# LayerNorm statistics steps and output-projection buffering in the software-pipelined AdaLN attention kernel

A Trainium2 kernel in Tile, reviewed for correctness before it was run.

## The reference

~~~python
import numpy as np
import jax
import jax.numpy as jnp
def _softmax(x, axis=-1):
    return jax.nn.softmax(x, axis=axis)
def _gelu(x):
    return jax.nn.gelu(x, approximate=True)
def _silu(x):
    return jax.nn.silu(x)
def _sigmoid(x):
    return jax.nn.sigmoid(x)
def _layernorm(x, axis=-1, eps=1e-05):
    m = jnp.mean(x, axis=axis, keepdims=True)
    v = jnp.var(x, axis=axis, keepdims=True)
    return (x - m) / jnp.sqrt(v + eps)
def _scatter_add(tgt, idx, src, axis=0):
    return tgt.at[idx].add(src)
def _segment_sum(src, seg, n):
    return jax.ops.segment_sum(src, seg, n)
kernel_name = 'mk_adaln_d1_jaxref_r4_dd0465'
def setup_inputs(seed: int=0):
    np.random.seed(seed)
    _w = jnp.asarray
    def _L0_attn_setup():
        import jax, jax.numpy as jnp
        import numpy as np
        D_MODEL = 256
        NUM_HEADS = 16
        D_HEAD = D_MODEL // NUM_HEADS
        LN_EPS = 1e-05
        def apply_rope(x):
            L = x.shape[2]
            inv_freq = 1.0 / 10000.0 ** (jnp.arange(0, D_HEAD, 2, dtype=jnp.float32) / D_HEAD)
            freqs = jnp.arange(L, dtype=jnp.float32)[:, None] * inv_freq[None, :]
            sin = jnp.sin(freqs)[None, None]
            cos = jnp.cos(freqs)[None, None]
            x1 = x[..., ::2]
            x2 = x[..., 1::2]
            rot = jnp.stack([x1 * cos - x2 * sin, x1 * sin + x2 * cos], axis=-1)
            return rot.reshape(x.shape)
        key = jax.random.key(seed)
        ks = jax.random.split(key, 10)
        B, L = (4, 512)
        s = 1.0 / np.sqrt(D_MODEL)
        inp = {'x': jax.random.normal(ks[0], (B, L, D_MODEL), dtype=jnp.float32), 'ln_gamma': jnp.ones((D_MODEL,), jnp.float32), 'ln_beta': jnp.zeros((D_MODEL,), jnp.float32), 'Wq': jax.random.normal(ks[1], (D_MODEL, D_MODEL), jnp.float32) * s, 'bq': jnp.zeros((D_MODEL,), jnp.float32), 'Wk': jax.random.normal(ks[2], (D_MODEL, D_MODEL), jnp.float32) * s, 'bk': jnp.zeros((D_MODEL,), jnp.float32), 'Wv': jax.random.normal(ks[3], (D_MODEL, D_MODEL), jnp.float32) * s, 'bv': jnp.zeros((D_MODEL,), jnp.float32), 'Wo': jax.random.normal(ks[4], (D_MODEL, D_MODEL), jnp.float32) * s, 'bo': jnp.zeros((D_MODEL,), jnp.float32)}
        return inp
    _L0_attn_in = _L0_attn_setup()
    def _L0_ffn_setup():
        import jax, jax.numpy as jnp
        import numpy as np
        S, B, D, E, C, FF = (512, 4, 256, 8, 512, 1024)
        N = S * B
        key = jax.random.key(seed)
        ks = jax.random.split(key, 7)
        return {'hidden_states': jax.random.normal(ks[0], (S, B, D), dtype=jnp.float32), 'combine_weights': jax.random.uniform(ks[1], (N, E), dtype=jnp.float32), 'top_idx': jax.random.randint(ks[2], (C, E), 0, N, dtype=jnp.int64), 'W1': jax.random.normal(ks[3], (E, D, FF), dtype=jnp.float32) * (1.0 / np.sqrt(D)), 'b1': jnp.zeros((E, FF), dtype=jnp.float32), 'W2': jax.random.normal(ks[4], (E, FF, D), dtype=jnp.float32) * (1.0 / np.sqrt(FF)), 'b2': jnp.zeros((E, D), dtype=jnp.float32)}
    _L0_ffn_in = _L0_ffn_setup()
    _L0_c = _w((lambda *s: np.random.randn(*s).astype(np.float32) * 0.05)(16, 256))
    _L0_wmod = _w((lambda *s: np.random.randn(*s).astype(np.float32) * 0.05)(256, 6 * 256) * 256 ** (-0.5))
    _d = {'L0_attn_x': _L0_attn_in['x'], 'L0_attn_ln_gamma': _L0_attn_in['ln_gamma'], 'L0_attn_ln_beta': _L0_attn_in['ln_beta'], 'L0_attn_Wq': _L0_attn_in['Wq'], 'L0_attn_bq': _L0_attn_in['bq'], 'L0_attn_Wk': _L0_attn_in['Wk'], 'L0_attn_bk': _L0_attn_in['bk'], 'L0_attn_Wv': _L0_attn_in['Wv'], 'L0_attn_bv': _L0_attn_in['bv'], 'L0_attn_Wo': _L0_attn_in['Wo'], 'L0_attn_bo': _L0_attn_in['bo'], 'L0_ffn_combine_weights': _L0_ffn_in['combine_weights'], 'L0_ffn_top_idx': _L0_ffn_in['top_idx'], 'L0_ffn_W1': _L0_ffn_in['W1'], 'L0_ffn_b1': _L0_ffn_in['b1'], 'L0_ffn_W2': _L0_ffn_in['W2'], 'L0_ffn_b2': _L0_ffn_in['b2'], 'L0_c': _L0_c, 'L0_wmod': _L0_wmod}
    _x0 = _d['L0_attn_x']
    _d['L0_attn_x'] = jax.random.normal(jax.random.fold_in(jax.random.key(seed), 1), (16, 1024, 256), dtype=_x0.dtype)
    del _x0
    return _d
def reference(L0_attn_x, L0_attn_ln_gamma, L0_attn_ln_beta, L0_attn_Wq, L0_attn_bq, L0_attn_Wk, L0_attn_bk, L0_attn_Wv, L0_attn_bv, L0_attn_Wo, L0_attn_bo, L0_ffn_combine_weights, L0_ffn_top_idx, L0_ffn_W1, L0_ffn_b1, L0_ffn_W2, L0_ffn_b2, L0_c, L0_wmod):
    def _L0_attn_ref(x, ln_gamma, ln_beta, Wq, bq, Wk, bk, Wv, bv, Wo, bo):
        import jax, jax.numpy as jnp
        import numpy as np
        D_MODEL = 256
        NUM_HEADS = 16
        D_HEAD = D_MODEL // NUM_HEADS
        LN_EPS = 1e-05
        def apply_rope(x):
            L = x.shape[2]
            inv_freq = 1.0 / 10000.0 ** (jnp.arange(0, D_HEAD, 2, dtype=jnp.float32) / D_HEAD)
            freqs = jnp.arange(L, dtype=jnp.float32)[:, None] * inv_freq[None, :]
            sin = jnp.sin(freqs)[None, None]
            cos = jnp.cos(freqs)[None, None]
            x1 = x[..., ::2]
            x2 = x[..., 1::2]
            rot = jnp.stack([x1 * cos - x2 * sin, x1 * sin + x2 * cos], axis=-1)
            return rot.reshape(x.shape)
        B, L, _ = x.shape
        mu = jnp.mean(x, axis=-1, keepdims=True)
        var = jnp.mean(jnp.square(x - mu), axis=-1, keepdims=True)
        xn = (x - mu) * jax.lax.rsqrt(var + LN_EPS) * ln_gamma + ln_beta
        def heads(t):
            return t.reshape(B, L, NUM_HEADS, D_HEAD).transpose(0, 2, 1, 3)
        q = heads(xn @ Wq + bq)
        k = heads(xn @ Wk + bk)
        v = heads(xn @ Wv + bv)
        q = apply_rope(q)
        k = apply_rope(k)
        scores = jnp.einsum('bhid,bhjd->bhij', q, k) / jnp.sqrt(jnp.float32(D_HEAD))
        mask = jnp.tril(jnp.ones((L, L), jnp.float32))[None, None]
        scores = scores * mask + (1.0 - mask) * -1000000000.0
        probs = jax.nn.softmax(scores, axis=-1)
        out = jnp.einsum('bhij,bhjd->bhid', probs, v)
        out = out.transpose(0, 2, 1, 3).reshape(B, L, D_MODEL)
        out = out @ Wo + bo
        return x + out
    def _L0_ffn_ref(hidden_states, combine_weights, top_idx, W1, b1, W2, b2):
        import jax, jax.numpy as jnp
        import numpy as np
        S, B, D, E, C, FF = (512, 4, 256, 8, 512, 1024)
        N = S * B
        s, b, d = hidden_states.shape
        x = hidden_states.reshape(-1, d)
        tok = top_idx.T
        gathered = x[tok]
        h = jax.nn.gelu(jnp.einsum('ecd,edf->ecf', gathered, W1) + b1[:, None, :])
        out_e = jnp.einsum('ecf,efd->ecd', h, W2) + b2[:, None, :]
        e_ids = jnp.arange(tok.shape[0])[:, None]
        w = combine_weights[tok, e_ids]
        weighted = (out_e * w[..., None]).reshape(-1, d)
        out = jnp.zeros_like(x).at[tok.reshape(-1)].add(weighted)
        return out.reshape(s, b, d)
    x = L0_attn_x
    mod = (_silu(L0_c) @ L0_wmod).reshape(L0_c.shape[0], 6, 1, -1)
    sa, ca, ga, sb, cb, gb = (mod[:, 0], mod[:, 1], mod[:, 2], mod[:, 3], mod[:, 4], mod[:, 5])
    ga = (2 * (ga >= 0) - 1) * jnp.maximum(jnp.abs(ga), 0.25)
    gb = (2 * (gb >= 0) - 1) * jnp.maximum(jnp.abs(gb), 0.25)
    h = _layernorm(x, axis=-1) * (1 + ca) + sa
    x = x + ga * _L0_attn_ref(h, L0_attn_ln_gamma, L0_attn_ln_beta, L0_attn_Wq, L0_attn_bq, L0_attn_Wk, L0_attn_bk, L0_attn_Wv, L0_attn_bv, L0_attn_Wo, L0_attn_bo)
    h = _layernorm(x, axis=-1) * (1 + cb) + sb
    x = x + gb * _L0_ffn_ref(h, L0_ffn_combine_weights, L0_ffn_top_idx, L0_ffn_W1, L0_ffn_b1, L0_ffn_W2, L0_ffn_b2)
    return x
_drawn_inputs = setup_inputs
def setup_inputs(seed=0):
    import zlib
    import numpy as np
    out = dict(_drawn_inputs(seed))
    spreads = {'L0_attn_ln_gamma': (1.0, 0.6),
     'L0_attn_ln_beta': (0.0, 0.322),
     'L0_attn_bq': (0.0, 0.8),
     'L0_attn_bk': (0.0, 0.8),
     'L0_attn_bv': (0.0, 0.325),
     'L0_attn_bo': (0.0, 0.341),
     'L0_ffn_b1': (0.0, 0.8),
     'L0_ffn_b2': (0.0, 0.8)}
    factors = {}
    for name, (base, spread) in spreads.items():
        noise = np.random.default_rng([zlib.crc32(name.encode()), seed]).standard_normal(out[name].shape)
        drawn = base * np.exp(spread * noise) if base else spread * noise
        out[name] = jnp.asarray(drawn.astype(out[name].dtype))
    for name, factor in factors.items():
        out[name] = (out[name] * factor).astype(out[name].dtype)
    return out
~~~

## The kernel before

This version deadlocked:

~~~text
DeadlockException: Deadlock detected!
Tile x_4_3628 (needed by I-3629, InstDMACopy from kernel.py::199) is waiting for a slot of tag 'x' of pool 'two' (bufs=4); all of that tag's slots are held by x_0_299, x_1_521, x_2_525, x_3_2018.
Tile mod_4_3630 (needed by I-3631, InstDMACopy from kernel.py::201) is waiting for a slot of tag 'mod' of pool 'two' (bufs=4); all of that tag's slots are held by mod_0_301, mod_1_523, mod_2_527, mod_3_2020.
Tile pn_0_1_1_3293 (needed by I-3294, InstMatmult from kernel.py::469) is waiting for a slot of tag 'misc' of pool 'ps_1' (bufs=1); all of that tag's slots are held by pn_0_1_0_3287.
Tile onT_0_1_3286 (needed by I-3292, InstTensorCopy from kernel.py::470) is waiting for a slot of tag 'onT' of pool 'wk' (bufs=1); all of that tag's slots are held by onT_0_0_3141.
If the tiles on a line above must be live at the same time, raise bufs= for their tag or give some of them another tag.
  line 756, in kernel: r = run_bass_kernel_spmd(build(arrays), [arrays], core_ids=[0])
  line 750, in build: with tile.TileContext(nc) as tc:
~~~

~~~python
from contextlib import ExitStack
import numpy as np
import concourse.bass as bass
import concourse.tile as tile
from concourse import mybir
from concourse.bass import ts
from concourse.masks import make_identity
from concourse._compat import with_exitstack
F32 = mybir.dt.float32
BF16 = mybir.dt.bfloat16
F32R = mybir.dt.float32r
I32 = mybir.dt.int32
AF = mybir.ActivationFunctionType
ALU = mybir.AluOpType
AX = mybir.AxisListType
P = 128
EPS = 1e-5
ET = mybir.EngineType
ORDERED = {ET.PE, ET.DVE, ET.Activation, ET.Pool}
NEG = -1e30
@with_exitstack
def adaln_block_kernel(
    ctx: ExitStack,
    tc: tile.TileContext,
    x: bass.AP,
    ln_gamma: bass.AP,
    ln_beta: bass.AP,
    Wq: bass.AP,
    bq: bass.AP,
    Wk: bass.AP,
    bk: bass.AP,
    Wv: bass.AP,
    bv: bass.AP,
    Wo: bass.AP,
    bo: bass.AP,
    combine: bass.AP,
    top_idx: bass.AP,
    W1: bass.AP,
    b1: bass.AP,
    W2: bass.AP,
    b2: bass.AP,
    cT: bass.AP,
    wmod: bass.AP,
    rope_cos: bass.AP,
    rope_sin: bass.AP,
    out: bass.AP,
):
    nc = tc.nc
    B, L, D = x.shape
    H = 16
    DH = D // H
    KC = D // P
    NT = L // P
    GH = 4
    NG = H // GH
    W = 32
    QC = 512
    NC = L // QC
    TC = QC // P
    scale = 1.0 / float(np.sqrt(DH))
    const = ctx.enter_context(tc.tile_pool(name="const", bufs=1))
    dram = ctx.enter_context(tc.tile_pool(name="dram", bufs=1, space=bass.MemoryType.DRAM))
    ident = const.tile([P, P], F32, name="ident")
    make_identity(nc, ident)
    eps = const.tile([P, NT], F32, name="eps")
    nc.vector.memset(eps, EPS)
    mhalf = const.tile([P, NT], F32, name="mhalf")
    nc.vector.memset(mhalf, -0.5)
    mod_a = dram.tile([B, 3 * D], F32, name="mod_a")
    mod_b = dram.tile([B, 3 * D], F32, name="mod_b")
    with tc.tile_pool(name="mod", bufs=1) as mp, tc.tile_pool(
        name="mod_ps", bufs=2, space=bass.MemoryType.PSUM
    ) as mps:
        c_sb = mp.tile([P, KC, B], F32, name="c_sb")
        nc.sync.dma_start(out=c_sb, in_=cT.rearrange("(k p) b -> p k b", p=P))
        wm = mp.tile([P, KC, 6 * D], F32, name="wm")
        nc.sync.dma_start(out=wm, in_=wmod.rearrange("(k p) n -> p k n", p=P))
        sg = mp.tile([P, KC, B], F32, name="sg")
        nc.scalar.activation(sg, c_sb, AF.Sigmoid)
        nc.vector.tensor_mul(sg, sg, c_sb)
        mod = mp.tile([B, 6 * D], F32, name="mod")
        for n in range(6 * D // 512):
            ps = mps.tile([B, 512], F32, name="ps")
            for k in range(KC):
                nc.tensor.matmul(
                    ps, lhsT=sg[:, k, :], rhs=wm[:, k, ts(n, 512)], start=(k == 0), stop=(k == KC - 1)
                )
            nc.scalar.copy(mod[:, ts(n, 512)], ps)
        for half, dst in ((0, mod_a), (1, mod_b)):
            o = half * 3 * D
            m3 = mod[:, o : o + 3 * D]
            sc, g = m3[:, D : 2 * D], m3[:, 2 * D : 3 * D]
            nc.vector.tensor_scalar_add(sc, sc, 1.0)
            sign = mp.tile([B, D], F32, name="sign")
            nc.vector.tensor_scalar(sign, g, 0.0, 2.0, ALU.is_ge, ALU.mult)
            nc.vector.tensor_scalar_add(sign, sign, -1.0)
            mag = mp.tile([B, D], F32, name="mag")
            nc.vector.tensor_mul(mag, g, sign)
            nc.vector.tensor_scalar_max(mag, mag, 0.25)
            nc.vector.tensor_mul(g, mag, sign)
            nc.sync.dma_start(out=dst[:, :], in_=m3)
    VW = DH + 1
    HD = DH // 2
    blocks = [(c, j) for c in range(NC) for j in range((c + 1) * TC)]
    NS = len(blocks)
    mid = TC
    MAX_BLOCKS = (
        [(i, 0) for i in range(TC - 1, -1, -1)]
        + [(i, 0) for i in range(TC, NT)]
        + [(i, 1) for i in range(NT - 1, TC - 1, -1)]
    )
    with ExitStack() as actx:
        wts = actx.enter_context(tc.tile_pool(name="wts", bufs=1))
        ps_s = actx.enter_context(tc.tile_pool(name="ps_s", bufs=3, space=bass.MemoryType.PSUM))
        ps_1 = actx.enter_context(tc.tile_pool(name="ps_1", bufs=1, space=bass.MemoryType.PSUM))
        wqk = wts.tile([P, KC, 2, 2, P], F32, name="wqk")
        bcol = wts.tile([P, 2, 2], F32, name="bcol")
        wv_sb = wts.tile([P, KC, D], F32, name="wv_sb")
        wo_sb = wts.tile([P, KC, D], F32, name="wo_sb")
        for dst, src in ((wv_sb, Wv), (wo_sb, Wo)):
            nc.sync.dma_start(out=dst, in_=src.rearrange("(k p) n -> p k n", p=P))
        bo_bc = wts.tile([P, D], F32, name="bo_bc")
        nc.sync.dma_start(out=bo_bc, in_=bo.partition_broadcast(P))
        bvc = wts.tile([P, KC], F32, name="bvc")
        nc.sync.dma_start(out=bvc, in_=bv.rearrange("(k p) -> p k", p=P))
        gam = wts.tile([P, KC], F32, name="gam")
        nc.sync.dma_start(out=gam, in_=ln_gamma)
        bet = wts.tile([P, KC], F32, name="bet")
        nc.sync.dma_start(out=bet, in_=ln_beta)
        cosT = wts.tile([P, L], F32, name="cosT")
        sinT = wts.tile([P, L], F32, name="sinT")
        with tc.tile_pool(name="tab", bufs=1) as tb:
            for n, (wsrc, bsrc) in enumerate(((Wq, bq), (Wk, bk))):
                raw = tb.tile([P, KC, D], F32, name=f"raw{n}", tag=f"raw{n}")
                nc.sync.dma_start(out=raw, in_=wsrc.rearrange("(k p) n -> p k n", p=P))
                for e in range(2):
                    nc.vector.tensor_copy(wqk[:, :, n, e, :], raw[:, :, e::2])
                nc.sync.dma_start(out=bcol[:, n, :], in_=bsrc.rearrange("(p e) -> p e", e=2))
            for dst, src, nm, o in ((cosT, rope_cos, "cos", 0), (sinT, rope_sin, "sin", 1)):
                tab = tb.tile([P, NT, DH], F32, name=f"tab_{nm}", tag=f"tab_{nm}")
                nc.sync.dma_start(out=tab, in_=src)
                for c in range(NC):
                    wide = tb.tile([P, TC, P], F32, name=f"wide_{nm}_{c}", tag="wide")
                    nc.vector.tensor_copy(
                        wide.rearrange("p t (h d) -> p t h d", d=HD),
                        tab[:, ts(c, TC), None, o::2].to_broadcast([P, TC, H, HD]),
                    )
                    pt = ps_1.tile([P, TC, P], F32, name=f"ptab_{nm}_{c}", tag="misc")
                    for i in range(TC):
                        nc.tensor.transpose(pt[:, i, :], wide[:, i, :], ident)
                    nc.scalar.copy(dst[:, ts(c, QC)], pt.rearrange("p t q -> p (t q)"))
        pbo = ps_1.tile([P, D], F32, name="pbo", tag="misc")
        for k in range(KC):
            nc.tensor.matmul(
                pbo,
                lhsT=bvc[:, k : k + 1].to_broadcast([P, P]),
                rhs=wo_sb[:, k, :],
                start=(k == 0),
                stop=(k == KC - 1),
            )
        nc.vector.tensor_tensor(bo_bc, pbo, bo_bc, ALU.add)
        two = actx.enter_context(tc.tile_pool(name="two", bufs=2))
        wk = actx.enter_context(tc.tile_pool(name="wk", bufs=2))
        identb = wts.tile([P, P], BF16, name="identb")
        nc.vector.tensor_copy(identb, ident)
        cmask = wts.tile([P, P], BF16, name="cmask")
        nc.gpsimd.memset(cmask, 0.0)
        nc.gpsimd.affine_select(
            out=cmask, in_=cmask, compare_op=ALU.is_ge, fill=NEG, base=0, pattern=[[-1, P]], channel_multiplier=1
        )
        v_tiles = []
        for n in range(2):
            t = wts.tile([P, NT, H * VW + W - VW], F32, name=f"v_pad{n}", tag=f"v_pad{n}")
            nc.gpsimd.memset(t, 0.0)
            nc.vector.memset(
                t[:, :, 0 : H * VW].rearrange("p t (h c) -> p t h c", c=VW)[:, :, :, DH : DH + 1], 1.0
            )
            v_tiles.append(t)
        RING = 3
        q_ring, k_ring = (
            [wts.tile([P, L], F32, name=f"{nm}o{n}", tag=f"{nm}o{n}") for n in range(RING)] for nm in "qk"
        )
        ops_d = [dram.tile([2, H, W, L], F32, name=f"ops{n}", tag=f"ops{n}") for n in range(2)]
        with tc.tile_pool(name="cst", bufs=1) as cp:
            zeros = cp.tile([P, L], F32, name="zeros")
            nc.vector.memset(zeros, 0.0)
            ones = cp.tile([H, L], F32, name="ones")
            nc.vector.memset(ones, 1.0)
            for d in ops_d:
                for n in range(2):
                    for r in range(DH, W):
                        one = n == 1 and r == DH
                        nc.sync.dma_start(out=d[n, :, r, :], in_=ones if one else zeros[0:H, :])
        max_d = [dram.tile([NC, GH, QC], F32, name=f"max{n}", tag=f"max{n}") for n in range(2)]
        S = [dict() for _ in range(B)]
        def load(b):
            s = S[b]
            s["x"] = two.tile([P, NT, D], F32, name=f"x_{b}", tag="x", bufs=4)
            nc.sync.dma_start(out=s["x"], in_=x[b].rearrange("(t p) d -> p t d", p=P))
            s["mod"] = two.tile([P, 3, D], F32, name=f"mod_{b}", tag="mod", bufs=4)
            nc.sync.dma_start(
                out=s["mod"].rearrange("p a d -> p (a d)"),
                in_=mod_a[b, :].partition_broadcast(P),
            )
        def steps_h(b, half):
            s = S[b]
            mine = {}
            def stat(of, i):
                if i == 0:
                    mine["st"] = wk.tile([P, TC, 6], F32, name=f"st_{of}_{b}_{half}", tag="st")
                src = s["x"][:, half * TC + i, :] if of == "x" else s["h", half][:, i, :]
                nc.vector.bn_stats(mine["st"][:, i, :], src)
            def whole(of):
                mv = wk.tile([P, TC, 2], F32, name=f"mv_{of}_{b}_{half}", tag="mv")
                for i in range(TC):
                    nc.vector.bn_aggr(mv[:, i, :], mine["st"][:, i, :])
                mine["r"] = wk.tile([P, TC], F32, name=f"rstd_{of}_{b}_{half}", tag="rstd")
                nc.vector.tensor_scalar(mine["r"], mv[:, :, 1], EPS, -0.5, ALU.add, ALU.pow)
                mine["n"] = wk.tile([P, TC], F32, name=f"nmr_{of}_{b}_{half}", tag="nmr")
                nc.vector.scalar_tensor_tensor(mine["n"], mv[:, :, 0], -1.0, mine["r"], ALU.mult, ALU.mult)
            def norm(of, u):
                if of == "x" and u == 0:
                    s["h", half] = wk.tile([P, TC, D], F32, name=f"h_{b}_{half}", tag="h")
                h = s["h", half]
                for i in (2 * u, 2 * u + 1):
                    nc.scalar.activation(
                        h[:, i, :],
                        s["x"][:, half * TC + i, :] if of == "x" else h[:, i, :],
                        AF.Identity,
                        bias=mine["n"][:, i : i + 1],
                        scale=mine["r"][:, i : i + 1],
                    )
            def row(n):
                return (bo_bc[:, None, :] if n is None else s["mod"][:, n : n + 1, :]).to_broadcast([P, 2, D])
            def turn(u, n, op):
                h = s["h", half][:, ts(u, 2), :]
                nc.gpsimd.tensor_tensor(h, h, row(n), op)
            def rest(u, n, op):
                if n is None and u == 0:
                    mine["rest"] = wk.tile([P, TC, D], F32, name=f"r_{b}_{half}", tag="r", bufs=1)
                r = mine["rest"][:, ts(u, 2), :]
                nc.gpsimd.tensor_tensor(r, s["h", half][:, ts(u, 2), :] if n is None else r, row(n), op)
            def onto(u):
                xh = s["x"][:, half * TC + 2 * u : half * TC + 2 * u + 2, :]
                nc.gpsimd.tensor_tensor(xh, xh, mine["rest"][:, ts(u, 2), :], ALU.add)
            return (
                [lambda i=i: stat("x", i) for i in range(TC)]
                + [lambda: whole("x")]
                + [lambda u=u: norm("x", u) for u in range(2)]
                + [lambda u=u: turn(u, 1, ALU.mult) for u in range(2)]
                + [lambda u=u: turn(u, 0, ALU.add) for u in range(2)]
                + [lambda i=i: stat("h", i) for i in range(TC)]
                + [lambda: (whole("h"), rest(0, None, ALU.add))]
                + [lambda: rest(1, None, ALU.add)]
                + [lambda u=u: (norm("h", u), rest(u, 2, ALU.mult)) for u in range(2)]
                + [lambda u=u: onto(u) for u in range(2)]
            )
        def step_xT(b, half, k):
            s = S[b]
            if k == 0:
                s["xnT", half] = wk.tile([P, KC, QC], F32, name=f"xnT_{b}_{half}", tag="xnT")
            pt = ps_1.tile([P, TC, P], F32, name=f"ptx_{b}_{half}_{k}", tag="misc")
            for i in range(TC):
                nc.tensor.transpose(pt[:, i, :], s["h", half][:, i, ts(k, P)], ident)
            nc.scalar.activation(
                s["xnT", half][:, k, :],
                pt.rearrange("p t q -> p (t q)"),
                AF.Identity,
                bias=bet[:, k : k + 1],
                scale=gam[:, k : k + 1],
            )
        def step_qk(b, half, n, e, k):
            s = S[b]
            xt = s["xnT", half]
            if k == 0:
                s["ps"] = ps_1.tile([P, QC], F32, name=f"pqk_{b}_{half}_{n}_{e}", tag="misc")
            ps = s["ps"]
            nc.tensor.matmul(
                ps, lhsT=wqk[:, k, n, e, :], rhs=xt[:, k, :], start=(k == 0), stop=(k == KC - 1)
            )
            if k < KC - 1:
                return
            for f, tab in enumerate((cosT, sinT)):
                t = wk.tile([P, QC], F32, name=f"rot_{b}_{half}_{n}_{e}_{f}", tag=f"rot{e}{f}")
                nc.vector.scalar_tensor_tensor(
                    t, ps, bcol[:, n, e : e + 1], tab[:, ts(half, QC)], ALU.add, ALU.mult
                )
                s["rot", e, f] = t
            if e == 0:
                return
            first, second = s["rot", 0, 0], s["rot", 0, 1]
            nc.gpsimd.tensor_tensor(first, first, s["rot", 1, 1], ALU.subtract)
            nc.gpsimd.tensor_tensor(second, second, s["rot", 1, 0], ALU.add)
            for o, t in ((0, first), (HD, second)):
                nc.sync.dma_start(out=ops_d[b % 2][n, :, o : o + HD, ts(half, QC)], in_=t)
        def step_v(b, t):
            s = S[b]
            xt = s["xnT", t // TC]
            if t % 2 == 0:
                s["ps"] = ps_1.tile([P, 2, D], F32, name=f"pv_{b}_{t}", tag="misc")
            pv = s["ps"]
            for k in range(KC):
                nc.tensor.matmul(
                    pv[:, t % 2, :],
                    lhsT=xt[:, k, ts(t % TC, P)],
                    rhs=wv_sb[:, k, :],
                    start=(k == 0),
                    stop=(k == KC - 1),
                )
            if t % 2 == 0:
                return
            nc.scalar.copy(
                v_tiles[b % 2][:, t - 1 : t + 1, 0 : H * VW].rearrange("p t (h c) -> p t h c", c=VW)[
                    :, :, :, 0:DH
                ],
                pv.rearrange("p t (h d) -> p t h d", d=DH),
            )
        def prepare(b):
            return (
                [[lambda half=half, k=k: step_xT(b, half, k) for k in range(KC)] for half in range(NC)],
                [
                    [
                        lambda half=half, n=n, e=e, k=k: step_qk(b, half, n, e, k)
                        for n in range(2)
                        for e in range(2)
                        for k in range(KC)
                    ]
                    for half in range(NC)
                ],
                [lambda t=t: step_v(b, t) for t in range(NT)],
            )
        def slot(b, G):
            return (b * NG + G) % RING
        def operands(b, G):
            src = ops_d[b % 2]
            for n, ring in enumerate((q_ring, k_ring)):
                nc.sync.dma_start(
                    out=ring[slot(b, G)],
                    in_=src[n, G * GH : (G + 1) * GH, :, :].rearrange("h d t -> (h d) t"),
                )
        def maxima(b, G):
            mt = {}
            q, k = q_ring[slot(b, G)], k_ring[slot(b, G)]
            def block(i, c):
                half = i // TC
                if half not in mt:
                    mt[half] = wk.tile([P, half + 1, GH, TC], F32, name=f"mt_{b}_{G}_{half}", tag=f"mt{half}")
                w = min(QC, (i + 1) * P - c * QC)
                diag = c == half
                def products(pair):
                    sc = ps_s.tile([P, 2, QC], F32, name=f"m_{b}_{G}_{i}_{c}_{pair}", tag="s")
                    for hh in range(2):
                        rows = slice(W * (2 * pair + hh), W * (2 * pair + hh + 1))
                        nc.tensor.matmul(
                            sc[:, hh, 0:w],
                            lhsT=q[rows, ts(i, P)],
                            rhs=k[rows, c * QC : c * QC + w],
                            start=True,
                            stop=not diag,
                        )
                    return sc
                def rest(pair, sc):
                    if diag:
                        for hh in range(2):
                            nc.tensor.matmul(
                                sc[:, hh, w - P : w], lhsT=identb, rhs=cmask, start=False, stop=True
                            )
                    nc.vector.tensor_reduce(
                        mt[half][:, c, 2 * pair : 2 * pair + 2, i % TC],
                        sc[:, :, 0:w],
                        AX.X,
                        ALU.max,
                        negate=True,
                    )
                return products, rest
            def both():
                t = mt[1]
                nc.vector.tensor_tensor(t[:, 0], t[:, 0], t[:, 1], ALU.min)
            def place(half):
                n = GH * TC
                pt = ps_1.tile([n, P], F32, name=f"pm_{b}_{G}_{half}", tag="misc")
                nc.tensor.transpose(pt, mt[half][:, 0].rearrange("p h t -> p (h t)"), ident)
                mr = wk.tile([n, P], F32, name=f"mr_{b}_{G}_{half}", tag="mr")
                nc.scalar.copy(mr, pt)
                d = max_d[G % 2]
                nc.sync.dma_start(out=d[half].rearrange("h (t p) -> (h t) p", p=P), in_=mr)
                nc.sync.dma_start(out=q[DH::W, ts(half, QC)], in_=d[half])
            units = [block(*u) for u in MAX_BLOCKS]
            return units, both, place
        def attend(b, G):
            s = S[b]
            acc, ps = {}, {}
            q, k = q_ring[slot(b, G)], k_ring[slot(b, G)]
            def scores(c, j):
                q0 = max(c * QC, j * P)
                w = (c + 1) * QC - q0
                def products(pair):
                    sc = ps_s.tile([P, 2, QC], F32, name=f"s_{b}_{G}_{c}_{j}_{pair}", tag="s")
                    for hh in range(2):
                        rows = slice(W * (2 * pair + hh), W * (2 * pair + hh + 1))
                        nc.tensor.matmul(
                            sc[:, hh, 0:w],
                            lhsT=k[rows, ts(j, P)],
                            rhs=q[rows, q0 : q0 + w],
                            start=True,
                            stop=True,
                        )
                    return sc
                def rest(pair, sc):
                    if pair == 0:
                        ps[c, j] = wk.tile([P, GH, QC], F32, name=f"p_{b}_{G}_{c}_{j}", tag="p", bufs=3)
                    p = ps[c, j]
                    nc.scalar.activation(p[:, 2 * pair : 2 * pair + 2, 0:w], sc[:, :, 0:w], AF.Exp, scale=scale)
                    if pair == 1 and j * P >= c * QC:
                        nc.gpsimd.affine_select(
                            out=p[:, :, 0:P],
                            in_=p[:, :, 0:P],
                            compare_op=ALU.is_ge,
                            fill=0.0,
                            base=0,
                            pattern=[[0, GH], [1, P]],
                            channel_multiplier=-1,
                        )
                return products, rest
            def values(c, j):
                v = v_tiles[b % 2]
                q0 = max(c * QC, j * P)
                w = (c + 1) * QC - q0
                last = (c + 1) * TC - 1
                if j == 0:
                    acc[c] = ps_1.tile([P, QC], F32, name=f"o_{b}_{G}_{c}", tag="acc")
                for g in range(GH):
                    h = G * GH + g
                    nc.tensor.matmul(
                        acc[c][W * g : W * (g + 1), QC - w : QC],
                        lhsT=v[:, j, h * VW : h * VW + W],
                        rhs=ps[c, j][:, g, 0:w],
                        start=(j == 0),
                        stop=(j == last),
                    )
            def finish(c):
                if G == 0:
                    s["o", c] = wk.tile([P, TC, D], F32, name=f"o_{b}_{c}", tag=f"o{c}")
                oT = wk.tile([P, QC], F32, name=f"oT_{b}_{G}_{c}", tag="oT")
                nc.scalar.copy(oT, acc[c])
                def turn():
                    pt = ps_1.tile([P, TC, P], F32, name=f"po_{b}_{G}_{c}", tag="misc")
                    for k in range(TC):
                        nc.tensor.transpose(pt[:, k, :], oT[:, ts(k, P)], ident)
                    p4 = pt.rearrange("p t (g c) -> p t g c", c=W)
                    rden = wk.tile([P, TC, GH], F32, name=f"rden_{b}_{G}_{c}", tag="rden")
                    nc.vector.reciprocal(rden, p4[:, :, :, DH])
                    nc.vector.tensor_tensor(
                        s["o", c][:, :, G * GH * DH : (G + 1) * GH * DH].rearrange("p t (g d) -> p t g d", d=DH),
                        p4[:, :, :, 0:DH],
                        rden[:, :, :, None].to_broadcast([P, TC, GH, DH]),
                        ALU.mult,
                    )
                return turn
            return scores, values, finish
        def project(b):
            s = S[b]
            oTs = {}
            def turn(c, k):
                if k == 0:
                    oTs[c] = wk.tile([P, KC, QC], F32, name=f"onT_{b}_{c}", tag="onT", bufs=1)
                pt = ps_1.tile([P, TC, P], F32, name=f"pn_{b}_{c}_{k}", tag="misc")
                for i in range(TC):
                    nc.tensor.transpose(pt[:, i, :], s["o", c][:, i, ts(k, P)], ident)
                nc.scalar.copy(oTs[c][:, k, :], pt.rearrange("p t q -> p (t q)"))
            def out_(c, t):
                t0 = c * TC + t
                if t % 2 == 0:
                    s["pw"] = ps_1.tile([P, 2, D], F32, name=f"pw_{b}_{t0}", tag="misc")
                po = s["pw"]
                for k in range(KC):
                    nc.tensor.matmul(
                        po[:, t % 2, :],
                        lhsT=oTs[c][:, k, ts(t, P)],
                        rhs=wo_sb[:, k, :],
                        start=(k == 0),
                        stop=(k == KC - 1),
                    )
                if t % 2 == 0:
                    return
                y = wk.tile([P, 2, D], F32, name=f"y_{b}_{t0}", tag="y")
                nc.vector.tensor_tensor(y, po, s["mod"][:, 2:3, :].to_broadcast([P, 2, D]), ALU.mult)
                nc.gpsimd.tensor_tensor(y, y, s["x"][:, t0 - 1 : t0 + 1, :], ALU.add)
                nc.sync.dma_start(
                    out=out[b * L + (t0 - 1) * P : b * L + (t0 + 1) * P, :].rearrange("(t p) d -> p t d", p=P),
                    in_=y,
                )
            return [
                ([lambda c=c, k=k: turn(c, k) for k in range(KC)], [lambda c=c, t=t: out_(c, t) for t in range(TC)])
                for c in range(NC)
            ]
        extra = [[] for _ in range((B + 1) * NG * NS)]
        def spread(items, first, last):
            for n, item in enumerate(items):
                extra[first + n * (last - first) // len(items)].append(item)
        pairs = [G * NS + n for G in range(NG) for n in (2, mid + 2, mid + 4, mid + 6)]
        def doubles(items, first):
            for n, item in enumerate(items):
                extra[first[n // 2] + n % 2].append(item)
        order = actx.enter_context(tc.manual_schedule(engines=ORDERED))
        load(0)
        for item in steps_h(0, 0) + steps_h(0, 1):
            item()
        turns, turned, vs = prepare(0)
        for half in range(NC):
            for item in turns[half] + turned[half]:
                item()
        for item in vs:
            item()
        load(1)
        load(2)
        operands(0, 0)
        operands(0, 1)
        units, both, place = maxima(0, 0)
        hs = steps_h(1, 0) + steps_h(1, 1)
        for n, (products, rest) in enumerate(units):
            tiles = [products(pair) for pair in range(2)]
            for pair in range(2):
                rest(pair, tiles[pair])
            if n == TC:
                place(0)
            for item in hs[n * len(hs) // NS : (n + 1) * len(hs) // NS]:
                item()
        both()
        place(1)
        for b in range(B):
            at0 = b * NG * NS
            at = lambda n, items: extra[at0 + n].extend(items)
            if b + 1 < B:
                turns, turned, vs = prepare(b + 1)
                at(0, turns[0])
                at(mid, turns[1])
                doubles(turned[0] + turned[1], [at0 + n for n in pairs[:8]])
                doubles(vs, [at0 + n for n in pairs[12:]])
            if b > 0:
                first = 2 * NS if b + 1 < B else 0
                for c in range(NC):
                    pn, pw = project(b - 1)[c]
                    at(first + c * mid, pn)
                    doubles(pw, [at0 + n for n in pairs if n > first][2 * c : 2 * c + 2])
            if b + 1 == B:
                pn, pw = project(b)[0]
                for n, item in enumerate(pn):
                    at(NG * NS - 6 + n, [item])
                doubles(pw, [at0 + n for n in pairs[14:]])
            if b + 2 < B:
                spread(steps_h(b + 2, 0) + steps_h(b + 2, 1), at0 + mid + 2, at0 + NG * NS)
            if b + 3 < B:
                at(NG * NS - 10, [lambda b=b: load(b + 3)])
            for G in range(NG):
                nb, nG = (b, G + 2) if G + 2 < NG else (b + 1, G + 2 - NG)
                if nb < B:
                    at(G * NS + 4, [lambda nb=nb, nG=nG: operands(nb, nG)])
        behind = None
        for b in range(B):
            for G in range(NG):
                nb, nG = (b, G + 1) if G + 1 < NG else (b + 1, 0)
                units, both, place = maxima(nb, nG) if nb < B else ([], None, None)
                scores, values, finish = attend(b, G)
                for n, (c, j) in enumerate(blocks):
                    products, rest = scores(c, j)
                    m_products, m_rest = units[n] if units else (None, None)
                    def burst(pair):
                        sc = products(pair)
                        mx = m_products(1 - pair) if units else None
                        rest(pair, sc)
                        if units:
                            m_rest(1 - pair, mx)
                    burst(0)
                    if not units:
                        burst(1)
                    if n == 0 and behind:
                        if behind[2]:
                            behind[2](1)
                        behind[0](*blocks[-1])
                        turn = behind[1](1)
                    elif n > 0:
                        if n == mid and place:
                            place(0)
                        values(*blocks[n - 1])
                        if n == mid:
                            turn = finish(0)
                    if units:
                        burst(1)
                    if n == mid + 1 or n == 1 and behind:
                        turn()
                    for item in extra[(b * NG + G) * NS + n]:
                        item()
                    if n == NS - 1 and both:
                        both()
                behind = values, finish, place
        behind[0](*blocks[-1])
        behind[1](1)()
        for items in project(B - 1)[1]:
            for item in items:
                item()
    C, E = top_idx.shape
    FF = W1.shape[2]
    NF = FF // P
    NCT = C // P
    N = combine.shape[0]
    shift = L.bit_length() - 1
    assert L == 1 << shift
    idx_pool = ctx.enter_context(tc.tile_pool(name="idx_pool", bufs=1))
    fw = ctx.enter_context(tc.tile_pool(name="fw", bufs=2))
    fk = ctx.enter_context(tc.tile_pool(name="fk", bufs=2))
    fps = ctx.enter_context(tc.tile_pool(name="fps", bufs=2, space=bass.MemoryType.PSUM))
    idx = idx_pool.tile([P, NCT, E], I32, name="idx")
    nc.sync.dma_start(out=idx, in_=top_idx.rearrange("(t p) e -> p t e", p=P))
    bidx = idx_pool.tile([P, NCT, E], I32, name="bidx")
    nc.vector.tensor_single_scalar(bidx, idx, shift, ALU.arith_shift_right)
    widx = idx_pool.tile([P, NCT, E], I32, name="widx")
    nc.vector.tensor_scalar_min(widx, idx, float(N - 1))
    idxf = idx_pool.tile([P, NCT, E], F32, name="idxf")
    nc.vector.tensor_copy(idxf, idx)
    b1_sb = idx_pool.tile([P, E, NF], F32, name="b1_sb")
    nc.sync.dma_start(out=b1_sb, in_=b1)
    def gather(dst, table, index):
        nc.gpsimd.indirect_dma_start(
            out=dst,
            out_offset=None,
            in_=table,
            in_offset=bass.IndirectOffsetOnAxis(ap=index, axis=0),
        )
    xg = idx_pool.tile([P, E, NCT, D], F32, name="xg")
    for e in range(E):
        for t in range(NCT):
            gather(xg[:, e, t, :], out[:, :], idx[:, t, e : e + 1])
    for e in range(E):
        w1_sb = fw.tile([P, KC, FF], F32, name=f"w1_{e}", tag="w1")
        nc.sync.dma_start(out=w1_sb, in_=W1[e].rearrange("(k p) f -> p k f", p=P))
        w2_sb = fw.tile([P, NF, D], F32, name=f"w2_{e}", tag="w2")
        nc.sync.dma_start(out=w2_sb, in_=W2[e].rearrange("(k p) d -> p k d", p=P))
        b2_bc = fw.tile([P, D], F32, name=f"b2_{e}", tag="b2")
        nc.sync.dma_start(out=b2_bc, in_=b2[e].partition_broadcast(P))
        modg = fw.tile([P, NCT, 3 * D], F32, name=f"modg_{e}", tag="modg")
        cw = fw.tile([P, NCT, E], F32, name=f"cw_{e}", tag="cw")
        for t in range(NCT):
            gather(modg[:, t, :], mod_b[:, :], bidx[:, t, e : e + 1])
            gather(cw[:, t, :], combine[:, :], widx[:, t, e : e + 1])
        xe = xg[:, e, :, :]
        mv = fk.tile([P, NCT, 2], F32, name=f"fmv_{e}", tag="fmv")
        for t in range(NCT):
            st = fk.tile([P, 6], F32, name=f"fst_{e}_{t}", tag="fst")
            nc.vector.bn_stats(st, xe[:, t, :])
            nc.vector.bn_aggr(mv[:, t, :], st)
        rstd = fk.tile([P, NCT], F32, name=f"frstd_{e}", tag="frstd")
        nc.gpsimd.tensor_tensor(rstd, mv[:, :, 1], eps[:, :NCT], ALU.add)
        nc.gpsimd.tensor_tensor(rstd, rstd, mhalf[:, :NCT], ALU.pow)
        hn = fk.tile([P, NCT, D], F32, name=f"hn_{e}", tag="hn")
        for t in range(NCT):
            nc.vector.tensor_scalar(
                hn[:, t, :], xe[:, t, :], mv[:, t, 0:1], rstd[:, t : t + 1], ALU.subtract, ALU.mult
            )
        nc.vector.tensor_tensor(hn, hn, modg[:, :, D : 2 * D], ALU.mult)
        nc.vector.tensor_tensor(hn, hn, modg[:, :, 0:D], ALU.add)
        hT = fk.tile([P, KC, C], F32, name=f"hT_{e}", tag="hT")
        for k in range(KC):
            pt = fps.tile([P, NCT, P], F32, name=f"fpt_{e}_{k}", tag="fpt")
            for t in range(NCT):
                nc.tensor.transpose(pt[:, t, :], hn[:, t, ts(k, P)], ident)
            nc.vector.tensor_copy(hT[:, k, :], pt.rearrange("p t q -> p (t q)"))
        gT = fk.tile([P, NF, C], F32, name=f"gT_{e}", tag="gT")
        for f in range(NF):
            ph = fps.tile([P, C], F32, name=f"ph_{e}_{f}", tag="ph")
            for k in range(KC):
                nc.tensor.matmul(
                    ph, lhsT=w1_sb[:, k, ts(f, P)], rhs=hT[:, k, :], start=(k == 0), stop=(k == KC - 1)
                )
            nc.scalar.activation(
                gT[:, f, :], ph, AF.Gelu_apprx_tanh, bias=b1_sb[:, e, f : f + 1]
            )
        for t in range(NCT):
            po = fps.tile([P, D], F32, name=f"fo_{e}_{t}", tag="fo")
            for f in range(NF):
                nc.tensor.matmul(
                    po, lhsT=gT[:, f, ts(t, P)], rhs=w2_sb[:, f, :], start=(f == 0), stop=(f == NF - 1)
                )
            y = fk.tile([P, D], F32, name=f"fy_{e}_{t}", tag="fy")
            nc.vector.tensor_tensor(y, po, b2_bc, ALU.add)
            nc.vector.scalar_tensor_tensor(
                y, y, cw[:, t, e : e + 1], modg[:, t, 2 * D : 3 * D], ALU.mult, ALU.mult
            )
            pi = fps.tile([P, P], F32, name=f"pi_{e}_{t}", tag="fpt")
            nc.tensor.transpose(pi, idxf[:, t, e : e + 1].to_broadcast([P, P]), ident)
            same = fk.tile([P, P], F32, name=f"same_{e}_{t}", tag="same")
            nc.vector.tensor_scalar(same, pi, idxf[:, t, e : e + 1], None, ALU.is_equal)
            psum = fps.tile([P, D], F32, name=f"fs_{e}_{t}", tag="fs")
            nc.tensor.matmul(psum, lhsT=same, rhs=y, start=True, stop=True)
            cur = fk.tile([P, D], F32, name=f"cur_{e}_{t}", tag="cur")
            gather(cur, out[:, :], idx[:, t, e : e + 1])
            nc.vector.tensor_tensor(cur, psum, cur, ALU.add)
            nc.gpsimd.indirect_dma_start(
                out=out[:, :],
                out_offset=bass.IndirectOffsetOnAxis(ap=idx[:, t, e : e + 1], axis=0),
                in_=cur,
                in_offset=None,
            )
def rope_tables(L, d):
    inv = (np.float32(1.0) / np.float32(10000.0) ** (np.arange(0, d, 2, dtype=np.float32) / np.float32(d))).astype(
        np.float32
    )
    a = (np.arange(L, dtype=np.float32)[:, None] * inv[None, :]).astype(np.float64)
    cos = np.repeat(np.cos(a), 2, axis=1)
    sin = np.stack([-np.sin(a), np.sin(a)], axis=-1).reshape(L, d)
    def tiled(t):
        return np.ascontiguousarray(t.astype(np.float32).reshape(L // P, P, d).transpose(1, 0, 2))
    return tiled(cos), tiled(sin)
def laid_out(inputs):
    a = {k: np.asarray(v) for k, v in inputs.items()}
    _, L, D = a["L0_attn_x"].shape
    E, FF = a["L0_ffn_b1"].shape
    cos, sin = rope_tables(L, 16)
    def by_partition(v):
        return v.reshape(*v.shape[:-1], v.shape[-1] // P, P)
    arrays = [
        a["L0_attn_x"],
        by_partition(a["L0_attn_ln_gamma"]).T,
        by_partition(a["L0_attn_ln_beta"]).T,
        *(a[f"L0_attn_{n}"] for n in ("Wq", "bq", "Wk", "bk", "Wv", "bv", "Wo", "bo")),
        a["L0_ffn_combine_weights"],
        a["L0_ffn_top_idx"],
        a["L0_ffn_W1"],
        by_partition(a["L0_ffn_b1"]).transpose(2, 0, 1),
        a["L0_ffn_W2"],
        a["L0_ffn_b2"],
        a["L0_c"].T,
        a["L0_wmod"],
        cos,
        sin,
    ]
    names = (
        "x ln_gamma ln_beta Wq bq Wk bk Wv bv Wo bo combine top_idx W1 b1 W2 b2 cT wmod rope_cos rope_sin"
    ).split()
    return {f"in_{n}_dram": np.ascontiguousarray(v) for n, v in zip(names, arrays, strict=True)}
def build(arrays):
    import concourse.bacc as bacc
    nc = bacc.Bacc("TRN2", target_bir_lowering=False, num_devices=1)
    args = [
        nc.dram_tensor(n, v.shape, mybir.dt.from_np(v.dtype), kind="ExternalInput").ap()
        for n, v in arrays.items()
    ]
    B, L, D = arrays["in_x_dram"].shape
    args.append(nc.dram_tensor("out_0_dram", (B * L, D), F32, kind="ExternalOutput").ap())
    with tile.TileContext(nc) as tc:
        adaln_block_kernel(tc, *args)
    return nc
def kernel(**inputs):
    from concourse.bass_utils import run_bass_kernel_spmd
    arrays = laid_out(inputs)
    r = run_bass_kernel_spmd(build(arrays), [arrays], core_ids=[0])
    return r.results[0]["out_0_dram"].reshape(inputs["L0_attn_x"].shape)
~~~

## The change

The change removes the slot deadlock in the interleaved output projection by giving the transposed attention output, tag `onT`, the pool's default two buffers. Both column halves of a batch can then be in flight at once. It also moves the reciprocal standard deviation of both layer norms from VectorE to GpSimd, as an add of `eps` and a `pow` with `mhalf`. The product `-mean * rstd` is now formed at the start of `norm`, one step later, so VectorE does not wait directly behind the GpSimd work.

~~~diff
--- before.py
+++ after.py
@@ -214,14 +214,17 @@
                 mv = wk.tile([P, TC, 2], F32, name=f"mv_{of}_{b}_{half}", tag="mv")
                 for i in range(TC):
                     nc.vector.bn_aggr(mv[:, i, :], mine["st"][:, i, :])
                 mine["r"] = wk.tile([P, TC], F32, name=f"rstd_{of}_{b}_{half}", tag="rstd")
-                nc.vector.tensor_scalar(mine["r"], mv[:, :, 1], EPS, -0.5, ALU.add, ALU.pow)
-                mine["n"] = wk.tile([P, TC], F32, name=f"nmr_{of}_{b}_{half}", tag="nmr")
-                nc.vector.scalar_tensor_tensor(mine["n"], mv[:, :, 0], -1.0, mine["r"], ALU.mult, ALU.mult)
+                mine["mean"] = mv[:, :, 0]
+                nc.gpsimd.tensor_tensor(mine["r"], mv[:, :, 1], eps[:, :TC], ALU.add)
+                nc.gpsimd.tensor_tensor(mine["r"], mine["r"], mhalf[:, :TC], ALU.pow)
             def norm(of, u):
                 if of == "x" and u == 0:
                     s["h", half] = wk.tile([P, TC, D], F32, name=f"h_{b}_{half}", tag="h")
+                if u == 0:
+                    mine["n"] = wk.tile([P, TC], F32, name=f"nmr_{of}_{b}_{half}", tag="nmr")
+                    nc.vector.scalar_tensor_tensor(mine["n"], mine["mean"], -1.0, mine["r"], ALU.mult, ALU.mult)
                 h = s["h", half]
                 for i in (2 * u, 2 * u + 1):
                     nc.scalar.activation(
                         h[:, i, :],
@@ -462,9 +465,9 @@
             s = S[b]
             oTs = {}
             def turn(c, k):
                 if k == 0:
-                    oTs[c] = wk.tile([P, KC, QC], F32, name=f"onT_{b}_{c}", tag="onT", bufs=1)
+                    oTs[c] = wk.tile([P, KC, QC], F32, name=f"onT_{b}_{c}", tag="onT")
                 pt = ps_1.tile([P, TC, P], F32, name=f"pn_{b}_{c}_{k}", tag="misc")
                 for i in range(TC):
                     nc.tensor.transpose(pt[:, i, :], s["o", c][:, i, ts(k, P)], ident)
                 nc.scalar.copy(oTs[c][:, k, :], pt.rearrange("p t q -> p (t q)"))
~~~

## The check

The check is the build for the chip, then a run in the instruction-level simulator with its race detector on. The run must end, and the outputs must be finite and agree with the reference within bounds. The ways it can end:

A. it passes
B. a data race: two accesses to the same memory (SBUF, PSUM or DRAM) that nothing orders, a PSUM bank conflict among them
C. a semaphore race: a wait that different increments can meet, or an increment or clear that is not ordered with a wait and can change what the wait sees
D. deadlock or hang: instructions wait on each other for ever, whether the build finds the cycle, the simulator stops, or the run times out
E. NaN or inf turns up in an output or on the way
F. wrong values: finite, but they differ from the reference by more than the check allows
G. a read of memory that was never written or still holds another tile's data, or an access out of bounds
H. the build refuses the kernel: no space, an operand or instruction that the hardware rules do not allow, or a check of the builder such as low-precision accumulation
I. the chip stops the program with an error

## The review, before the run

**Slots of `onT` (the old cycle).** For a middle batch, `first = 2 * NS = 24` and `pairs` is 2, 6, 8, 10, 14, 18, 20, 22, 26, 30, 32, 34, 38, 42, 44, 46.
- `project(b-1)[0]` puts its turns at step 24 and its `out_` items at 26, 27, 30, 31.
- `project(b-1)[1]` turns at 28 and writes at 32 to 35.
- At step 28 `onT_*_0` is still needed by the matmuls of steps 30 and 31, and PE, ACT, DVE and Pool follow code order. One buffer therefore gave the reported cycle through `misc`.
- With two buffers, `onT_*_1` takes the other slot. The next batch's `onT_*_0` needs a slot last read at step 31 of the previous loop.
- Last batch: `first = 0`, so turns fall at 0 and 4 and writes at 2, 3, 6, 7 and 8 to 11. `project(15)[0]` turns at 42 and 43 and writes at 44 to 47. The tail then takes the slot of `onT_14_1`. At most two are live.

**Other slots past the old stop.**
- `x` and `mod` (4): `load(b + 3)` at step 38 takes the slot of batch b-1, last read by `out_` at step 35. The wait in the old message was only a consequence.
- `misc` (1): every two-step user (`step_qk`, `step_v`, `out_`) opens at n = 2, 6, 8 or 10 and closes one step later. `place` and the `turn` of `finish` run only at n = 0, 1, 4 and 5, so none falls inside an open pair.
- `acc` (1): `finish(0)` copies it at n = 4 and `acc[1]` opens at n = 5. `acc[1]` is copied at the next n = 0.
- `o0`/`o1` (2): batch b first writes at steps 5 and 13. Batch b-1 is held to steps 24 and 28, and batch b-2 is already free.
- `h` (2): read by `step_xT` at steps 0 and 4. The next writers start after step 6.
- `xnT` (2): last read at step 47, next written at step 0.
- `s` (3) and `p` (3): each burst frees what the next one needs.

**New statistics code.** `mine["mean"] = mv[:, :, 0]` keeps a view of `mv` for one more step. The 42 items of `steps_h` spread one per step over 6 to 47, half 0 before half 1. At most two `mv` tiles, x then h, are live against two slots. The view is read in `norm(of, 0)` before any third `mv` is written.

`rstd` goes Pool to DVE and ACT through tracked tiles. `nmr` is written at `u == 0` and also serves `u == 1`. `eps[:, :TC]` is within `[P, NT]`, and both constants are memset at the start. The GpSimd `pow` form is the one the FFN uses, all its operands are in SBUF, and variance plus 1e-5 is positive.

In-place `norm("h", u)` overwrites `h` after `rest(u, None, ...)` has read it in code order, so the write-after-read is tracked.

**Space (least trusted place).** Per partition in bytes: const about 576, `wts` 60992, `two` 45056, `wk` 96128 with the second `onT`. With the 8192 of `cst` on top, the sum is 210944. The Trainium skill's SBUF page gives about 208 KiB usable, which is 212992, so roughly 2 KiB remain. It fits narrowly. PSUM is 6 banks for `s` plus `misc` plus `acc`, exactly 8. The FFN also uses 8 after the attention pools close.

**PSUM flags.** The four heads of `acc` write separate 32-partition quadrants, and `start=(j == 0)` covers the full 512 columns. The Trainium skill's PSUM page makes those groups independent. The two heads of an `s` tile lie in separate banks.

**Values.**
- Even and odd weight columns, `bcol` and the rope tables all agree on index h*8+d.
- The maxima step reads a zero row `DH` of q before `place` writes -max there, against the ones row of k.
- `bv @ Wo` is folded into `bo_bc`, valid because the probabilities sum to 1.
- Unmasked exponentials in diagonal blocks should stay far below fp32 overflow, with scaled scores near standard deviation 3. They are zeroed by `affine_select`.
- Repeated FFN indices are pre-summed through `same`.

**DRAM.** `ops_d` and `max_d` alternate by parity with reads before rewrites. The FFN gathers and scatters on `out` rely on tracked ordering and are unchanged.

Chances: A 82%, B 3%, C 1%, D 5%, E 1%, F 3%, G 2%, H 3%, I 0%.

Forecast: A.

## The result

The version passed the check. It also gave the right result on a Trainium2 chip.

## Why

**The `onT` cycle.** The earlier run decides this point. `NS` is 12 and `first = 2 * NS` is 24. In the loop for batch 1, `project(0)` fills `onT_0_0` at step 24, and its `out_` items stand at 26, 27, 30 and 31. The turns that fill `onT_0_1` stand at step 28. In code order the waiter's first write therefore lies between the holder's first write and its last reads.

With one buffer, the copy into `onT_0_1` waited for the slot of `onT_0_0`. That slot is not free until the matmuls of step 31 have read it. PE keeps code order and first meets the transposes of `pn_0_1_1`, which needs the `misc` slot. `pn_0_1_0` holds that slot until the same copy has read it.

The default two buffers of `wk` let that copy proceed. The line is `oTs[c] = wk.tile([P, KC, QC], F32, name=f"onT_{b}_{c}", tag="onT")`. A third live `onT` tile would bring the cycle back. None exists, because the next batch's first tile comes after steps 31 and 35 of this loop.

**`x` and `mod`.** `x_4` is loaded at step 38 of that loop. The last reader of `x_0` is the `out_` item at step 35, so the wait in the old message followed from the stuck projection. Four buffers are enough once it moves.

**The moved statistics.** `if u == 0:` in `norm` forms `nmr` afresh for `of == "x"` and for `of == "h"`. Had it been placed under `if of == "x" and u == 0:`, the second normalisation would have used the first one's shift, which is wrong; whether the check's bounds would catch it is not shown (not run). The view `mine["mean"]` stays valid because each `mv` is read in `norm(of, 0)` before the next `mv` is first written.

`rstd` passes from Pool to DVE and ACT through tracked tiles. Both `eps` and `mhalf` are memset before use. The FFN already uses two `nc.gpsimd.tensor_tensor` lines of the same form.

**`misc`, one buffer.** Every two-step user opens at n = 2, 6, 8 or 10 of a group and closes one step later. `place` and the `turn` of `finish` run at n = 0, 1, 4 and 5. A `turn` moved to n = 3 would ask for the slot while a pair holds it (not run).

**`ops_d`.** The last rotated rows of batch b+1 are written at step 23, and `operands(b + 1, 0)` is issued at step 28. Issued before 23, it would load some rows that still hold batch b-1 (in the loop for batch 0, rows never written), with no race reported, because the later write would be ordered after the read (not run).

**Space.** The review's sum is 210944 of about 212,800 bytes per partition, and the build accepted the layout. A third `onT` buffer adds 4096 bytes and by that count would exceed the limit (not run).

**Repeated indices.** `same` pre-sums the duplicates within a tile of 128 rows, so in one scatter every row that goes to the same index carries the same value.

**Not settled.** No run shown has only one of the two edits. The old message names `onT` and no statistics tile, so it supports the buffer. Whether the VectorE `pow` line would also have passed, and whether the GpSimd form is faster, is not shown.

## On a chip

A simulator pass leaves open the chip's real timing and its PSUM state: the Trainium skill's PSUM page says that the chip does not guard the accumulate bits, and that two engines in one bank and quadrant at once raise an error instead of waiting. Here a Trainium2 run also gave the right result, which closes correctness for that run. How fast it ran rests on nothing shown.

## The review in hindsight

The forecast was right. The deciding step was "With two buffers, `onT_*_1` takes the other slot. The next batch's `onT_*_0` needs a slot last read at step 31 of the previous loop." It placed the turns and the `out_` items in code order and counted live tiles for the middle batches, the last batch and the tail.

Three statements were loose without changing the outcome.
- "`p` (3): each burst frees what the next one needs" is not how `p` is freed: `values(*blocks[n - 1])` reads it one step later, so two are live and the third is spare.
- "At most two `mv` tiles, x then h, are live" overcounts, since the x tile is read for the last time before the h tile is written.
- The `mv` view is kept "for one more step" for x only. For h, the item `rest(1, None, ALU.add)` stands between, so it is two.

The place named as least trusted, SBUF space, held with about 2 KiB to spare by its own count.

## What to carry to other kernels

When a deadlock message names several tags, put each waiter and holder in code order and find the one whose holder is still read after the waiter's write; the other lines may only follow from it. After raising a buffer count, count the live tiles again for the first, middle and last trips, and sum the space against the limit. When a derived value is formed later than before, check that it is formed again for every new source and that its source tile is not replaced in between.
